# A change to a kernel

A Trainium2 kernel in raw Bass. Each change is traced through the code before it is run; then its result is given, and at the end why.

## The inputs

From the reference program:

~~~python
kernel_name = 'mk_lm_tower_d1_tok_ids256_r4_10e1e6'
~~~

The reference program's inputs, by name, type and shape:

~~~text
x: int32 [16, 512]
itok_BS_0_23: int32 [16, 512]
itok_BS_0_11: int32 [16, 512]
itok_BS_0_30: int32 [16, 512]
L0_tok_hw: float32 [4, 3]
L0_tok_ph: float32 [4, 3]
L0_tok_W1: float32 [24, 128]
L0_tok_b1: float32 [128]
L0_tok_W2: float32 [128, 64]
L0_tok_b2: float32 [64]
L0_tok_gamma: float32 [64]
L0_tok_beta: float32 [64]
L0_tok_Wres: float32 [24, 64]
L0_tok_bres: float32 [64]
L0_attn_Wq: float32 [512, 64]
L0_attn_Wk: float32 [64, 64]
L0_attn_Wv: float32 [64, 64]
L0_attn_Wo: float32 [64, 512]
L0_ffn_router_w1: float32 [64, 32]
L0_ffn_router_b1: float32 [32]
L0_ffn_router_w2: float32 [32, 6]
L0_ffn_router_b2: float32 [6]
L0_ffn_expert_w1: float32 [6, 64, 64]
L0_ffn_expert_b1: float32 [6, 64]
L0_ffn_expert_w2: float32 [6, 64, 64]
L0_ffn_expert_b2: float32 [6, 64]
L0_ffn_expert_w3: float32 [6, 64, 64]
L0_ffn_expert_b3: float32 [6, 64]
~~~

## The kernel

This version passes the check below. Parts that the changes do not touch are left out, as marked.

~~~python
import math
from contextlib import ExitStack
import numpy as np
import concourse.bass as bass
from concourse import mybir
B, S, C = 16, 512, 64
HEADS, KD = 8, 64
NE = 6
EP = NE // 2
HARM, PERIODS = 3, (7.0, 24.0, 12.0, 1.0)
FD = 2 * HARM * len(PERIODS)
FR = FD + 1
PAIRS = B // 2
TOK = 2 * S
HP = 2 * HEADS
HH = HP // 2
SLOTS = 4 * HP
PV_AT, MT_AT, TURN_AT = 13, 19, 22
GROUPS = 4
GCOL = B * S // GROUPS
LN_EPS = 1e-5
SCORE_SCALE = float(np.float32(1.0) / np.sqrt(KD // HEADS).astype(np.float32))
LAYOUT, WIDTH = {}, 0
for _name, _w in (("wv", 128), ("rw1", 128), ("e1", EP * 128), ("fourier", 7), ("wq", HEADS * 128),
                  ("wk", 128), ("wo", 4 * C), ("w1", 128), ("wres", 128), ("w2", C), ("gamma", C),
                  ("beta", C), ("rw2", NE), ("rb1", 1), ("e1b", EP), ("e2", EP * 128), ("e2b", EP),
                  ("e3", EP * 128), ("e3b", NE * C), ("ident", 128), ("rank", NE)):
    LAYOUT[_name] = (WIDTH, WIDTH + _w)
    WIDTH += _w
SPLIT = LAYOUT["e1"][1]
EARLY = LAYOUT["wq"][0]
P_H1, P_TOK, P_LNA, P_LNA2, P_LNB, P_LNB2 = (0, 2), (4, 6), 7, 10, 18, 21
P_T, P_V = (25, 27), (29, 31)
F_FIN, F_LN, F_LN2, F_T, F_R, F_L = 16, 17, 21, (25, 27), (29, 31), 33
F_GATE = 35
F_H1 = {(0, 0): 35, (0, 1): 36, (0, 2): 38, (1, 0): 43, (1, 1): 45, (1, 2): 46}
F_H2 = {(0, 0): 39, (0, 1): 41, (0, 2): 42, (1, 0): 48, (1, 1): 49, (1, 2): 51}
F_Y = (44, 46, 48, 50, 53, 55, 57, 59)
def tower(nc, ids, consts, out):
    F32, F32R, I32 = mybir.dt.float32, mybir.dt.float32r, mybir.dt.int32
    ALU, ACT, AX = mybir.AluOpType, mybir.ActivationFunctionType, mybir.AxisListType
    feat_dram = nc.dram_tensor("feat_scratch", (GROUPS, FR, GCOL), F32, kind="Internal").ap()
    ctx = ExitStack()
    with ctx:
        def sb(name, shape, dt=F32):
            return ctx.enter_context(nc.sbuf_tensor(name, shape, dt))
        def pb(name):
            return ctx.enter_context(nc.psum_tensor(name, [128, 512], F32))
        def sem(name):
            return ctx.enter_context(nc.semaphore(name))
        cst = sb("cst", [128, WIDTH])
        def k(name):
            return cst[:, LAYOUT[name][0]:LAYOUT[name][1]]
# ... lines 54 to 73 left out
        woz = sb("woz", [128, 2, 8, C])
        mt = sb("mt", [128, S])
        m = sb("m", [128, 2, 2, 4, HEADS, C])
        flat = m[:, :, :, :, :, :].rearrange("q a b j n c -> q (a b j n c)")
# ... lines 78 to 80 left out
        x2 = sb("x2", [128, 8, 2, C])
        xh = sb("xh", [128, TOK], F32R)
        xl = sb("xl", [128, TOK], F32R)
        rh = sb("rh", [128, TOK])
        gt = sb("gt", [128, 9, 8, NE])
        gs = sb("gs", [128, 10, 8])
        e1t = sb("e1t", [128, EP, S])
        e2t = sb("e2t", [128, EP, TOK])
        y = sb("y", [128, 2, NE, C])
# ... lines 90 to 92 left out
        m_bank, g_bank, r_bank, f_bank = pb("m_bank"), pb("g_bank"), pb("r_bank"), pb("f_bank")
# ... lines 94 to 97 left out
        (score, maxed, expd, rzd, wozd, pvd, mtd, turned_ps, mevd, gps, ghi, glo) = [
            sem(x) for x in ("score", "maxed", "expd", "rzd", "wozd", "pvd", "mtd", "turned_ps", "mevd", "gps", "ghi", "glo")]
        (h1_ps, h1_sb, tok_ps, tok_sb, h_sb, t_ps, kh_sb, kl_sb, v_ps, v_sb) = [
            sem(x) for x in ("h1_ps", "h1_sb", "tok_ps", "tok_sb", "h_sb", "t_ps", "kh_sb", "kl_sb", "v_ps", "v_sb")]
        ln_dve = [sem(f"ln_dve{n}") for n in range(3)]
        ln_pool = [sem(f"ln_pool{n}") for n in range(3)]
        (fin_ps, hatt_sb, x2t_ps, xh_sb, xl_sb, rh_ps, rh_sb, l_ps, gate, gate_act) = [
            sem(x) for x in ("fin_ps", "hatt_sb", "x2t_ps", "xh_sb", "xl_sb", "rh_ps", "rh_sb", "l_ps", "gate", "gate_act")]
        (e1_ps, e1_sb, e2_ps, e2_sb, y_ps, y_sb, y_pool, gated) = [
            sem(x) for x in ("e1_ps", "e1_sb", "e2_ps", "e2_sb", "y_ps", "y_sb", "y_pool", "gated")]
        LN_DVE, LN_POOL = 4, (6, 5, 5)
        GATE = 22
        def wait(eng, s, value):
            if isinstance(value, int) and value <= 0:
                return
            eng.wait_ge(s, value)
        block = ctx.enter_context(nc.Block())
        @block.sync
        def _(sp):
            sp.dma_start(ids_sb[:, :], ids).then_inc(load_ids, 16)
            sp.dma_start(cst[:, 0:EARLY], consts[:, 0:EARLY]).then_inc(load_cst, 16)
            sp.dma_start(cst[:, EARLY:], consts[:, EARLY:]).then_inc(load_cst2, 16)
            sp.wait_ge(feats, 1)
            for q in range(GROUPS):
                sp.dma_start(feat_dram[q, :, :], ang[32 * q:32 * q + FR, :]).then_inc(stored, 16)
            sp.wait_ge(stored, 16 * GROUPS)
            sp.wait_ge(feat_zero, 1)
            def fetch(i, grp, half):
                wait(sp, tok_ps, 2 * i)
                sp.dma_start(feat[0:FR, :], feat_dram[grp, :, half * TOK:(half + 1) * TOK]).then_inc(feat_in, 16)
            def store(i):
                sp.wait_ge(y_pool, 40 * i + 40)
                for b2 in range(2):
                    dst = out[2 * i + b2, :, :].rearrange("(h d) c -> d h c", d=KD)
                    sp.dma_start(dst, o[64 * b2:64 * b2 + 64, :, :]).then_inc(stored, 16)
            fetch(0, 0, 0)
            fetch(1, 0, 1)
            fetch(2, 1, 0)
            with sp.Fori(1, PAIRS - 3, 2) as i:
                fetch(i + 2, (i + 1) // 2, 1)
                store(i - 1)
                fetch(i + 3, (i + 3) // 2, 0)
                store(i)
            fetch(PAIRS - 1, GROUPS - 1, 1)
            for n in range(PAIRS - 4, PAIRS):
                store(n)
            sp.wait_ge(stored, 16 * GROUPS + 32 * PAIRS)
        @block.tensor
        def _(pe):
            wsl = {"wv": wsp[:, LAYOUT["wv"][0]:LAYOUT["wv"][1]],
                   "rw1": wsp[:, LAYOUT["rw1"][0]:LAYOUT["rw1"][1]],
                   "e1": wsp[:, LAYOUT["e1"][0]:LAYOUT["e1"][1]]}
            def both(dst, weights, high, low):
                pe.matmul(dst, weights, high, start=True, stop=False)
                return pe.matmul(dst, weights, low, start=False, stop=True)
            def scores(i, par, c):
                n, mm = c // 4, c % 4
                if mm == 0:
                    pe.wait_ge(glo, HP * i + n + 1)
                wait(pe, expd, SLOTS * i + c - 3)
                both(s_bank[mm][:, :], g[:, n % 2, mm * 128:(mm + 1) * 128],
                     kh[:, par, n // HEADS, :], kl[:, par, n // HEADS, :]).then_inc(score, 1)
            def queries(i, par, n):
                wait(pe, glo, HP * i + n)
                if n % 2 == 1:
                    wait(pe, mevd, HH * i + (n - 5) // 2)
                if n == 0:
                    wait(pe, kl_sb, 4 * i + 4)
                both(g_bank[:, :], qk[:, n % HEADS, :], kh[:, par, n // HEADS, :],
                     kl[:, par, n // HEADS, :]).then_inc(gps, 1)
            def pv(i, a, mm):
                if mm == 0:
                    pe.wait_ge(wozd, 2 * (HH * i + a) + 2)
                    wait(pe, mtd, HH * i + a)
                for hh in range(2):
                    last = pe.matmul(m_bank[64 * hh:64 * hh + 64, :], woz[:, a % 2, 4 * hh + mm, :],
                                     p[:, 8 * (a % 2) + 4 * hh + mm, :], start=(mm == 0), stop=(mm == 3))
                last.then_inc(pvd, 1)
            def turn(i, a, latest):
                pe.wait_ge(mtd, HH * i + a + 1)
                pe.wait_ge(glo, latest)
                for jj in range(4):
                    last = pe.transpose(g_bank[:, jj * 128:(jj + 1) * 128], mt[:, jj * 128:(jj + 1) * 128], k("ident"))
                last.then_inc(turned_ps, 1)
            def prep(kk, par, slot):
                for c in range(2):
                    if slot == P_H1[c]:
                        if c == 0:
                            pe.wait_ge(feat_in, 16 * kk + 16)
                        else:
                            pe.wait_ge(h1_sb, 2 * kk + 1)
                        pe.matmul(r_bank[:, :], k("w1"), feat[:, c * S:(c + 1) * S], start=True,
                                  stop=True).then_inc(h1_ps, 1)
                    if slot == P_TOK[c]:
                        pe.wait_ge(h1_sb, 2 * kk + 2)
                        if c:
                            pe.wait_ge(tok_sb, 2 * kk + 1)
                        for t in range(4):
                            cols = slice((4 * c + t) * 128, (4 * c + t + 1) * 128)
                            pe.matmul(r_bank[:, t * 128:(t + 1) * 128], feat[:, cols], k("wres"), start=True,
                                      stop=False, skip_group_check=True)
                            last = pe.matmul(r_bank[:, t * 128:t * 128 + C], h1t[:, cols], k("w2"), start=False,
                                             stop=True, skip_group_check=True)
                        last.then_inc(tok_ps, 1)
                    if slot == P_T[c]:
                        if c == 0:
                            pe.wait_ge(ln_pool[1], 5 * kk + 5)
                        else:
                            pe.wait_ge(kl_sb, 4 * kk + 2)
                        for t in range(4):
                            src = xn[:, 4 * c + t, :, :].rearrange("q a c -> q (a c)")
                            last = pe.transpose(r_bank[:, t * 128:(t + 1) * 128], src, k("ident"))
                        last.then_inc(t_ps, 1)
                    if slot == P_V[c]:
                        if c == 0:
                            pe.wait_ge(kl_sb, 4 * kk + 4)
                        else:
                            pe.wait_ge(v_sb, 4 * kk + 2)
                        def by_value_row(x):
                            return x[:, par, c, :].rearrange("q (a b) -> q b a", a=8)
                        both(r_bank[:, :], wsl["wv"], by_value_row(kh), by_value_row(kl)).then_inc(v_ps, 1)
            def ffn(i, par, slot):
                if slot == F_FIN:
                    pe.wait_ge(mevd, HH * i + HH)
                    for jj in range(4):
                        for b2 in range(2):
                            last = pe.matmul(f_bank[64 * b2:64 * b2 + 64, :], v[:, par, b2, jj, :],
                                             m[:, par, b2, jj, :, :], start=(jj == 0), stop=(jj == 3))
                    last.then_inc(fin_ps, 1)
                for c in range(2):
                    if slot == F_T[c]:
                        if c == 0:
                            pe.wait_ge(ln_pool[2], 5 * i + 5)
                        else:
                            pe.wait_ge(xl_sb, 2 * i + 1)
                        for t in range(4):
                            src = x2[:, 4 * c + t, :, :].rearrange("q a c -> q (a c)")
                            last = pe.transpose(f_bank[:, t * 128:(t + 1) * 128], src, k("ident"))
                        last.then_inc(x2t_ps, 1)
                    if slot == F_R[c]:
                        pe.wait_ge(xl_sb, 2 * i + 2)
                        if c:
                            pe.wait_ge(rh_sb, 2 * i + 1)
                        both(f_bank[:, :], wsl["rw1"], xh[:, c * S:(c + 1) * S],
                             xl[:, c * S:(c + 1) * S]).then_inc(rh_ps, 1)
                if slot == F_L:
                    pe.wait_ge(rh_sb, 2 * i + 2)
                    for t in range(8):
                        last = pe.matmul(f_bank[:, t * NE:(t + 1) * NE], rh[:, t * 128:(t + 1) * 128], k("rw2"),
                                         start=True, stop=True)
                    last.then_inc(l_ps, 1)
                for c in range(2):
                    for e in range(EP):
                        if slot == F_H1[c, e]:
                            if c == 0 and e == 0:
                                pe.wait_ge(gate, GATE * i + 2)
                            elif e:
                                pe.wait_ge(e1_sb, 6 * i + 3 * c + e)
                            else:
                                pe.wait_ge(e2_sb, 6 * i + 3)
                            both(f_bank[:, :], wsl["e1"][:, e * 128:(e + 1) * 128], xh[:, c * S:(c + 1) * S],
                                 xl[:, c * S:(c + 1) * S]).then_inc(e1_ps, 1)
                        if slot == F_H2[c, e]:
                            if e == 0:
                                pe.wait_ge(e1_sb, 6 * i + 3 * c + 3)
                            else:
                                pe.wait_ge(e2_sb, 6 * i + 3 * c + e)
                            pe.matmul(f_bank[:, :], k("e2")[:, e * 128:(e + 1) * 128], e1t[:, e, :], start=True,
                                      stop=True).then_inc(e2_ps, 1)
            def ffn_out(i, slot, prepped):
                for t in range(8):
                    if slot == F_Y[t]:
                        if t == 0:
                            if prepped:
                                pe.wait_ge(v_sb, 4 * (i + 2) + 4)
                            else:
                                wait(pe, y_sb, 8 * i)
                        else:
                            pe.wait_ge(y_sb, 8 * i + t)
                        if t % 4 == 0:
                            pe.wait_ge(e2_sb, 6 * i + 3 * (t // 4) + 3)
                        for e in range(EP):
                            last = pe.matmul(r_bank[:, e * 128:(e + 1) * 128], e2t[:, e, t * 128:(t + 1) * 128],
                                             k("e3")[:, e * 128:(e + 1) * 128], start=True, stop=True)
                        last.then_inc(y_ps, 1)
            def body(i, par, prev, nxt):
                for slot in range(SLOTS):
                    scores(i, par, slot)
                    if slot % 4 == 0 and (slot + 4 < SLOTS or nxt):
                        if slot + 4 < SLOTS:
                            queries(i, par, slot // 4 + 1)
                        else:
                            queries(i + 1, 1 - par, 0)
                    if slot % 2 == PV_AT % 2:
                        if slot >= PV_AT:
                            pv(i, (slot - PV_AT) // 8, (SLOTS + slot - PV_AT) % 8 // 2)
                        elif prev:
                            pv(i - 1, (SLOTS + slot - PV_AT) // 8, (SLOTS + slot - PV_AT) % 8 // 2)
                    if slot % 8 == TURN_AT % 8:
                        latest = HP * i + min(slot // 4 + 2, HP + nxt)
                        if slot >= TURN_AT:
                            turn(i, (slot - TURN_AT) // 8, latest)
                        elif prev:
                            turn(i - 1, (SLOTS + slot - TURN_AT) // 8, latest)
                    if nxt:
                        prep(i + 1, 1 - par, slot)
                    if prev:
                        ffn(i - 1, 1 - par, slot)
                        ffn_out(i - 1, slot, nxt)
            pe.wait_ge(load_cst, 16)
            pe.wait_ge(load_cst2, 16)
            for n in range(HEADS):
                pe.matmul(s_bank[n // 4][:, (n % 4) * 128:(n % 4 + 1) * 128], k("wq")[:, n * 128:(n + 1) * 128],
                          k("wk"), start=True, stop=True).then_inc(qk_ps, 1)
            pe.wait_ge(wsplit, 2)
            for slot in range(P_V[1] + 1):
                prep(0, 0, slot)
            pe.wait_ge(qk_lo, 2)
            queries(0, 0, 0)
            body(0, 0, False, True)
            with pe.Fori(1, PAIRS - 1, 2) as i:
                body(i, 1, True, True)
                body(i + 1, 0, True, True)
            body(PAIRS - 1, 1, True, False)
            for slot in range(SLOTS):
                if slot < PV_AT and slot % 2 == PV_AT % 2:
                    pv(PAIRS - 1, (SLOTS + slot - PV_AT) // 8, (SLOTS + slot - PV_AT) % 8 // 2)
                if slot < TURN_AT and slot % 8 == TURN_AT % 8:
                    turn(PAIRS - 1, (SLOTS + slot - TURN_AT) // 8, HP * PAIRS)
                ffn(PAIRS - 1, 1, slot)
                ffn_out(PAIRS - 1, slot, False)
        @block.scalar
        def _(act):
            def exps(i, c):
                act.wait_ge(maxed, SLOTS * i + c + 1)
                wait(act, pvd, 4 * (HH * i + c // 8 - 2) + c % 4 + 1)
                nc.scalar.activation(p[:, c % 16, :], s_bank[c % 4][:, :], ACT.Exp, bias=nmax[:, c % 16:c % 16 + 1],
                                     accum_out=z[:, c // 8 % 2, c % 8:c % 8 + 1]).then_inc(expd, 1)
            def queries_high(i, n):
                act.wait_ge(gps, HP * i + n + 1)
                nc.scalar.copy(g[:, n % 2, :], g_bank[:, :]).then_inc(ghi, 1)
            def copy_mt(i, a):
                act.wait_ge(pvd, 4 * (HH * i + a) + 4)
                nc.scalar.copy(mt[:, :], m_bank[:, :]).then_inc(mtd, 1)
            def copy_m(i, par, a):
                act.wait_ge(turned_ps, HH * i + a + 1)
                nc.scalar.copy(m[:, par, a // 4, :, 2 * (a % 4):2 * (a % 4) + 2, :].rearrange("q j n c -> q j (n c)"),
                               g_bank[:, :].rearrange("q (j c) -> q j c", j=4)).then_inc(mevd, 1)
            def head_pairs(i, par, slot, inner, prev):
                if slot % 8 == MT_AT % 8:
                    if slot >= MT_AT:
                        if inner:
                            copy_mt(i, (slot - MT_AT) // 8)
                    elif prev:
                        copy_mt(i - 1, (SLOTS + slot - MT_AT) // 8)
                if slot % 8 == TURN_AT % 8:
                    if slot >= TURN_AT:
                        if inner:
                            copy_m(i, par, (slot - TURN_AT) // 8)
                    elif prev:
                        copy_m(i - 1, 1 - par, (SLOTS + slot - TURN_AT) // 8)
            def prep(kk, par, slot):
                for c in range(2):
                    if slot == P_H1[c]:
                        act.wait_ge(h1_ps, 2 * kk + c + 1)
                        nc.scalar.activation(h1t[:, c * S:(c + 1) * S], r_bank[:, :], ACT.Relu).then_inc(h1_sb, 1)
                    if slot == P_T[c]:
                        act.wait_ge(t_ps, 2 * kk + c + 1)
                        for b2 in range(2):
                            nc.scalar.copy(keys(kh, par, b2, c), turned(b2)).then_inc(kh_sb, 1)
                    if slot == P_V[c]:
                        act.wait_ge(v_ps, 2 * kk + c + 1)
                        src = r_bank[:, :].rearrange("q (a b d) -> q a b d", b=2, d=C)
                        nc.scalar.copy(v[0:64, par, c, :, :], src[0:64, :, 0, :]).then_inc(v_sb, 1)
                        nc.scalar.copy(v[64:128, par, c, :, :], src[64:128, :, 1, :]).then_inc(v_sb, 1)
            def ffn(i, slot):
                for c in range(2):
                    if slot == F_T[c]:
                        act.wait_ge(x2t_ps, 2 * i + c + 1)
                        nc.scalar.copy(xh[:, c * S:(c + 1) * S], f_bank[:, :]).then_inc(xh_sb, 1)
                    if slot == F_R[c]:
                        act.wait_ge(rh_ps, 2 * i + c + 1)
                        nc.scalar.activation(rh[:, c * S:(c + 1) * S], f_bank[:, :], ACT.Relu,
                                             bias=k("rb1")).then_inc(rh_sb, 1)
                    for e in range(EP):
                        if slot == F_H1[c, e]:
                            act.wait_ge(e1_ps, 6 * i + 3 * c + e + 1)
                            nc.scalar.activation(e1t[:, e, :], f_bank[:, :], ACT.Relu,
                                                 bias=k("e1b")[:, e:e + 1]).then_inc(e1_sb, 1)
                if slot == F_GATE:
                    act.wait_ge(gate, GATE * i + 2)
                    nc.scalar.activation(gt[:, 1, :, :], gt[:, 0, :, :], ACT.Exp).then_inc(gate_act, 1)
                if slot == F_GATE + 5:
                    act.wait_ge(gate, GATE * i + 16)
                    nc.scalar.activation(gs[:, 7, :], gs[:, 6, :], ACT.Exp).then_inc(gate_act, 1)
            def body(i, par, prev, nxt):
                for slot in range(SLOTS):
                    exps(i, slot)
                    if slot % 4 == 0:
                        if slot + 4 < SLOTS:
                            queries_high(i, slot // 4 + 1)
                        elif nxt:
                            queries_high(i + 1, 0)
                    head_pairs(i, par, slot, True, prev)
                    if nxt:
                        prep(i + 1, 1 - par, slot)
                    if prev:
                        ffn(i - 1, slot)
            def keys(t, par, b2, c):
                return t[:, par, b2, :].rearrange("q (d hh) -> q d hh", d=8)[:, :, 32 * c:32 * c + 32].rearrange(
                    "q d (h e) -> q d h e", h=4)
            def turned(b2):
                return r_bank[:, :].rearrange("q (h b e d) -> q b d h e", h=4, b=2, e=8)[:, b2, :, :, :]
            act.wait_ge(angle, 9)
            nc.scalar.activation(turns[:, :], ang[:, :], ACT.Sin).then_inc(sine, 1)
            for q in range(2):
                act.wait_ge(qk_ps, 4 * q + 4)
                nc.scalar.activation(qk[:, 4 * q:4 * q + 4, :], s_bank[q][:, :].rearrange("q (n c) -> q n c", n=4),
                                     ACT.Copy, scale=SCORE_SCALE).then_inc(qk_hi, 1)
            for slot in range(P_V[1] + 2):
                prep(0, 0, slot)
            queries_high(0, 0)
            body(0, 0, False, True)
            with act.Fori(1, PAIRS - 1, 2) as i:
                body(i, 1, True, True)
                body(i + 1, 0, True, True)
            body(PAIRS - 1, 1, True, False)
            for slot in range(SLOTS):
                head_pairs(PAIRS, 0, slot, False, True)
                ffn(PAIRS - 1, slot)
        @block.vector
        def _(dve):
            def maxima(i, c):
                dve.wait_ge(score, SLOTS * i + c + 1)
                nc.vector.tensor_reduce(nmax[:, c % 16:c % 16 + 1], s_bank[c % 4][:, :], AX.X, ALU.max,
                                        negate=True).then_inc(maxed, 1)
            def queries_low(i, n):
                dve.wait_ge(ghi, HP * i + n + 1)
                nc.vector.tensor_tensor(g[64:128, n % 2, :], g_bank[64:128, :], g[64:128, n % 2, :].bitcast(F32),
                                        ALU.subtract).then_inc(glo, 1)
            def recip_sums(i, a):
                dve.wait_ge(expd, SLOTS * i + 8 * a + 8)
                nc.vector.reciprocal(rz[:, a % 2, :], z[:, a % 2, :]).then_inc(rzd, 1)
            def mean(n, i, x):
                nc.vector.tensor_reduce(st[n][:, 0, :], x, AX.X, ALU.add).then_inc(ln_dve[n], 1)
                dve.wait_ge(ln_dve[n], LN_DVE * i + 1)
                nc.vector.tensor_scalar(st[n][:, 1, :], st[n][:, 0, :], -1.0 / C, None,
                                        ALU.mult).then_inc(ln_dve[n], 1)
            def rstd(n, i):
                dve.wait_ge(ln_pool[n], LN_POOL[n] * i + 2)
                nc.vector.tensor_reduce(st[n][:, 2, :], sq[n][:, :, :], AX.X, ALU.add).then_inc(ln_dve[n], 1)
                dve.wait_ge(ln_dve[n], LN_DVE * i + 3)
                nc.vector.tensor_scalar(st[n][:, 3, :], st[n][:, 2, :], 1.0 / C, LN_EPS, ALU.mult,
                                        ALU.add).then_inc(ln_dve[n], 1)
            def keys(t, par, b2, c):
                return t[:, par, b2, :].rearrange("q (d hh) -> q d hh", d=8)[:, :, 32 * c:32 * c + 32].rearrange(
                    "q d (h e) -> q d h e", h=4)
            def turned(b2):
                return r_bank[:, :].rearrange("q (h b e d) -> q b d h e", h=4, b=2, e=8)[:, b2, :, :, :]
            def prep(kk, par, slot):
                for c in range(2):
                    if slot == P_TOK[c]:
                        dve.wait_ge(tok_ps, 2 * kk + c + 1)
                        nc.vector.tensor_copy(tok[:, 4 * c:4 * c + 4, :],
                                              r_bank[:, :].rearrange("q (t c) -> q t c", t=4)).then_inc(tok_sb, 1)
                    if slot == P_T[c]:
                        for b2 in range(2):
                            dve.wait_ge(kh_sb, 4 * kk + 2 * c + 2)
                            nc.vector.tensor_tensor(keys(kl, par, b2, c), turned(b2),
                                                    keys(kh, par, b2, c).bitcast(F32),
                                                    ALU.subtract).then_inc(kl_sb, 1)
                if slot == P_LNA:
                    dve.wait_ge(tok_sb, 2 * kk + 2)
                    mean(0, kk, tok[:, :, 0:C])
                if slot == P_LNA2:
                    rstd(0, kk)
                if slot == P_LNB:
                    dve.wait_ge(ln_pool[0], 6 * kk + 6)
                    nc.vector.scalar_tensor_tensor(out=h[:, par, :, :], in0=tok[:, :, C:], scalar=0.1,
                                                   in1=xc[0][:, :, :], op0=ALU.mult, op1=ALU.add).then_inc(h_sb, 1)
                    dve.wait_ge(h_sb, kk + 1)
                    mean(1, kk, h[:, par, :, :])
                if slot == P_LNB2:
                    rstd(1, kk)
            def bcast(x):
                return x.unsqueeze(2).to_broadcast([128, 8, NE])
            def gating(i, part):
                base = GATE * i
                def done(n, ins):
                    ins.then_inc(gate, 1)
                def after(n):
                    dve.wait_ge(gate, base + n)
                rank = k("rank").unsqueeze(1).to_broadcast([128, 8, NE])
                logits = f_bank[:, 0:8 * NE].rearrange("q (t e) -> q t e", t=8)
                G, V = (lambda n: gt[:, n, :, :]), (lambda n: gs[:, n, :])
                tt, red = nc.vector.tensor_tensor, nc.vector.tensor_reduce
                if part == 0:
                    dve.wait_ge(l_ps, i + 1)
# ... lines 496 to 530 left out
                if part == 5:
                    after(15)
                    done(17, tt(G(7), G(6), bcast(V(8)), ALU.is_equal))
                    dve.wait_ge(gate_act, 2 * i + 2)
                    done(18, nc.vector.tensor_scalar(V(9), V(7), 1.0, None, ALU.add))
                    after(18)
                    done(19, nc.vector.reciprocal(V(0), V(9)))
                    after(19)
                    done(20, tt(V(1), V(7), V(0), ALU.mult))
                if part == 6:
                    after(20)
                    tt(G(0), G(4), bcast(V(0)), ALU.mult).then_inc(gate, 1)
                    tt(G(1), G(7), bcast(V(1)), ALU.mult).then_inc(gate, 1)
                    after(22)
                    tt(G(8), G(0), G(1), ALU.add).then_inc(gated, 1)
            def ffn(i, par, slot):
                if slot == F_LN:
                    dve.wait_ge(fin_ps, i + 1)
                    nc.vector.tensor_tensor(hatt[:, :, :], h[:, par, :, :],
                                            f_bank[:, :].rearrange("q (t c) -> q t c", t=8),
                                            ALU.add).then_inc(hatt_sb, 1)
                    dve.wait_ge(hatt_sb, i + 1)
                    mean(2, i, hatt[:, :, :])
                if slot == F_LN2:
                    rstd(2, i)
                for c in range(2):
                    if slot == F_T[c]:
                        dve.wait_ge(xh_sb, 2 * i + c + 1)
                        nc.vector.tensor_tensor(xl[:, c * S:(c + 1) * S], f_bank[:, :],
                                                xh[:, c * S:(c + 1) * S].bitcast(F32),
                                                ALU.subtract).then_inc(xl_sb, 1)
                    for e in range(EP):
                        if slot == F_H2[c, e]:
                            dve.wait_ge(e2_ps, 6 * i + 3 * c + e + 1)
                            nc.vector.tensor_scalar(e2t[:, e, c * S:(c + 1) * S], f_bank[:, :],
                                                    k("e2b")[:, e:e + 1], 0.0, ALU.add, ALU.max).then_inc(e2_sb, 1)
                if slot == F_L + 1:
                    gating(i, 0)
                for part in range(1, 7):
                    if slot == F_GATE + part + (part > 4):
                        gating(i, part)
                for t in range(8):
                    if slot == F_Y[t]:
                        dve.wait_ge(y_ps, 8 * i + t + 1)
                        if t >= 2:
                            dve.wait_ge(y_pool, 40 * i + 5 * t - 5)
                        nc.vector.tensor_tensor(y[:, t % 2, :, :].rearrange("q e c -> q (e c)"), r_bank[:, 0:NE * C],
                                                k("e3b"), ALU.add).then_inc(y_sb, 1)
            def body(i, par, prev, nxt):
                for slot in range(SLOTS):
                    maxima(i, slot)
                    if slot % 4 == 1:
                        if slot + 4 < SLOTS:
                            queries_low(i, slot // 4 + 1)
                        elif nxt:
                            queries_low(i + 1, 0)
                    if slot % 8 == 1:
                        if slot >= 8:
                            recip_sums(i, slot // 8 - 1)
                        elif prev:
                            recip_sums(i - 1, HH - 1)
                    if nxt:
                        prep(i + 1, 1 - par, slot)
                    if prev:
                        ffn(i - 1, 1 - par, slot)
            def four(n):
                return cst[:, LAYOUT["fourier"][0] + n:LAYOUT["fourier"][0] + n + 1]
            period, harm, phase, quarter, shift, amp, one = (four(n) for n in range(7))
            two_pi = float(np.float32(2.0 * math.pi))
# ... lines 600 to 606 left out
            A, T = ang[:, :], turns[:, :]
            ts, stt = nc.vector.tensor_scalar, nc.vector.scalar_tensor_tensor
            nc.vector.memset(feat[:, :], 0.0).then_inc(feat_zero, 1)
            nc.vector.reciprocal(per_turn[:, :], period).then_inc(inverse, 1)
            dve.wait_ge(inverse, 1)
            ts(A, ids_sb[:, :], two_pi, per_turn[:, 0:1], ALU.mult, ALU.mult).then_inc(angle, 1)
# ... lines 613 to 624 left out
            ts(A, A, -pi, None, ALU.max).then_inc(angle, 1)
            nc.vector.tensor_copy(wsp[:, :], cst[:, 0:SPLIT]).then_inc(wsplit, 1)
            dve.wait_ge(wsplit, 1)
            nc.vector.tensor_tensor(wsp[64:128, :], cst[64:128, 0:SPLIT], wsp[64:128, :].bitcast(F32),
                                    ALU.subtract).then_inc(wsplit, 1)
            dve.wait_ge(sine, 1)
            ts(A, T, amp, one, ALU.mult, ALU.add).then_inc(feats, 1)
            for q in range(2):
                dve.wait_ge(qk_hi, q + 1)
                stt(out=qk[64:128, 4 * q:4 * q + 4, :].rearrange("q n c -> q (n c)"), in0=s_bank[q][64:128, :],
                    scalar=SCORE_SCALE, in1=qk[64:128, 4 * q:4 * q + 4, :].rearrange("q n c -> q (n c)").bitcast(F32),
                    op0=ALU.mult, op1=ALU.subtract).then_inc(qk_lo, 1)
            for slot in range(P_V[1] + 2):
                prep(0, 0, slot)
            queries_low(0, 0)
            body(0, 0, False, True)
            with dve.Fori(1, PAIRS - 1, 2) as i:
                body(i, 1, True, True)
                body(i + 1, 0, True, True)
            body(PAIRS - 1, 1, True, False)
            for slot in range(SLOTS):
                if slot == 1:
                    recip_sums(PAIRS - 1, HH - 1)
                ffn(PAIRS - 1, 1, slot)
        @block.gpsimd
        def _(pool):
            def over_sums(i, a):
                pool.wait_ge(rzd, HH * i + a + 1)
                for hh in range(2):
                    nc.gpsimd.tensor_tensor(woz[:, a % 2, 4 * hh:4 * hh + 4, :],
                                            k("wo").rearrange("q (m c) -> q m c", m=4),
                                            rz[:, a % 2, 4 * hh:4 * hh + 4].unsqueeze(2).to_broadcast([128, 4, C]),
                                            ALU.mult).then_inc(wozd, 1)
            def wide(x):
                return x.unsqueeze(2).to_broadcast([128, 8, C])
            def centre(n, i, x):
                pool.wait_ge(ln_dve[n], LN_DVE * i + 2)
                nc.gpsimd.tensor_tensor(xc[n][:, :, :], x, wide(st[n][:, 1, :]), ALU.add).then_inc(ln_pool[n], 1)
                pool.wait_ge(ln_pool[n], LN_POOL[n] * i + 1)
                nc.gpsimd.tensor_tensor(sq[n][:, :, :], xc[n][:, :, :], xc[n][:, :, :],
                                        ALU.mult).then_inc(ln_pool[n], 1)
            def normalise(n, i, *dsts):
                pool.wait_ge(ln_dve[n], LN_DVE * i + 4)
                nc.gpsimd.tensor_tensor(st[n][:, 4, :], st[n][:, 3, :], power[:, :], ALU.pow).then_inc(ln_pool[n], 1)
                pool.wait_ge(ln_pool[n], LN_POOL[n] * i + 3)
                for dst in dsts:
                    nc.gpsimd.tensor_tensor(dst, xc[n][:, :, :], wide(st[n][:, 4, :]),
                                            ALU.mult).then_inc(ln_pool[n], 1)
            def prep(kk, par, slot):
                if slot == P_LNA:
                    centre(0, kk, tok[:, :, 0:C])
                if slot == P_LNA2:
                    normalise(0, kk, xc[0][:, :, :])
                    pool.wait_ge(ln_pool[0], 6 * kk + 4)
                    for n, (w, op) in enumerate((("gamma", ALU.mult), ("beta", ALU.add))):
                        nc.gpsimd.tensor_tensor(xc[0][:, :, :], xc[0][:, :, :],
                                                k(w).unsqueeze(1).to_broadcast([128, 8, C]), op).then_inc(ln_pool[0], 1)
                        if n == 0:
                            pool.wait_ge(ln_pool[0], 6 * kk + 5)
                if slot == P_LNB:
                    centre(1, kk, h[:, par, :, :])
                if slot == P_LNB2:
                    normalise(1, kk, xn[:, :, 0, :], xn[:, :, 1, :])
            def ffn(i, slot):
                if slot == F_LN:
                    centre(2, i, hatt[:, :, :])
                if slot == F_LN2:
                    normalise(2, i, x2[:, :, 0, :], x2[:, :, 1, :])
                for t in range(8):
                    if slot == F_Y[t]:
                        base = 40 * i + 5 * t
                        if t == 0:
                            pool.wait_ge(gated, i + 1)
                            pool.wait_ge(stored, 16 * GROUPS + 32 * i)
                        pool.wait_ge(y_sb, 8 * i + t + 1)
                        yt, s2 = y[:, t % 2, :, :], ys[:, t % 2, :, :]
                        tt = nc.gpsimd.tensor_tensor
                        tt(yt, yt, gt[:, 8, t, :].unsqueeze(2).to_broadcast([128, NE, C]),
                           ALU.mult).then_inc(y_pool, 1)
                        pool.wait_ge(y_pool, base + 1)
                        tt(s2[:, 0:3, :], yt[:, 0:3, :], yt[:, 3:6, :], ALU.add).then_inc(y_pool, 1)
                        pool.wait_ge(y_pool, base + 2)
                        tt(s2[:, 3, :], s2[:, 0, :], s2[:, 1, :], ALU.add).then_inc(y_pool, 1)
                        tt(s2[:, 2, :], s2[:, 2, :], hatt[:, t, :], ALU.add).then_inc(y_pool, 1)
                        pool.wait_ge(y_pool, base + 4)
                        tt(o[:, t, :], s2[:, 2, :], s2[:, 3, :], ALU.add).then_inc(y_pool, 1)
            def body(i, par, prev, nxt):
                for slot in range(SLOTS):
                    if slot % 8 == 1:
                        if slot >= 8:
                            over_sums(i, slot // 8 - 1)
                        elif prev:
                            over_sums(i - 1, HH - 1)
                    if nxt:
                        prep(i + 1, 1 - par, slot)
                    if prev:
                        ffn(i - 1, slot)
# ... lines 722 to 735 left out
def laid_out(x):
    w = {n[3:]: np.asarray(a) for n, a in x.items() if n.startswith("L0_")}
    def rows(a):
        a = np.asarray(a, np.float32)
        a = a.reshape(a.shape[0], -1)
        return np.concatenate([a, np.zeros((128 - a.shape[0], a.shape[1]), np.float32)], 0)
    def every_row(a):
        return np.repeat(a.reshape(1, -1), 128, 0)
    def diagonal(a):
        d = np.zeros((EP, 2, a.shape[1], 2, a.shape[2]), np.float32)
        for e in range(2):
            d[:, e, :, e, :] = a[e::2]
        return d.transpose(1, 2, 0, 3, 4).reshape(2 * a.shape[1], -1)
    def cols(a):
        return a.reshape(EP, 2 * C).T
    parts = {}
    parts["wv"] = np.tile(w["attn_Wv"].T, (2, 2))
    r1 = np.tile(w["ffn_router_w1"], (2, 1))
    parts["rw1"] = np.concatenate([r1, np.zeros((128, 128 - r1.shape[1]), np.float32)], 1)
    parts["e1"] = np.tile(w["ffn_expert_w1"].transpose(1, 0, 2).reshape(C, -1), (2, 1))
    wq = w["attn_Wq"].reshape(HEADS, KD, C).transpose(1, 0, 2)
    parts["wq"] = rows(np.concatenate([wq, wq], 2))
    parts["wk"] = rows(np.tile(w["attn_Wk"], (1, 2)))
# ... lines 759 to 779 left out
    f[:FD, 1] = np.tile(np.repeat(np.arange(1, HARM + 1, dtype=np.float32), 2), n)
    f[:FD, 2] = np.repeat(w["tok_ph"].reshape(-1), 2)
    f[:FD, 3] = np.tile(np.array([0.0, 0.25], np.float32), n * HARM)
    f[:FD, 4] = np.tile(np.array([0.0, math.pi / 2], np.float32), n * HARM)
    f[:FD, 5] = np.repeat(w["tok_hw"].reshape(-1), 2)
    f[FD, 6] = 1.0
    parts["fourier"] = np.tile(f, (GROUPS, 1))
# ... lines 787 to 794 left out
def kernel(**inputs):
    import concourse.bacc as bacc
    from concourse.bass_utils import run_bass_kernel_spmd
    ids, consts = laid_out(inputs)
    nc = bacc.Bacc("TRN2", target_bir_lowering=False, num_devices=1)
    ids_d = nc.dram_tensor("ids", ids.shape, mybir.dt.from_np(ids.dtype), kind="ExternalInput").ap()
    cst_d = nc.dram_tensor("consts", consts.shape, mybir.dt.float32, kind="ExternalInput").ap()
    out_d = nc.dram_tensor("tower_out", (B, S, C), mybir.dt.float32, kind="ExternalOutput").ap()
    tower(nc, ids_d, cst_d, out_d)
    r = run_bass_kernel_spmd(nc, [{"ids": ids, "consts": consts}], core_ids=[0])
    return r.results[0]["tower_out"]
~~~

## The check

Each version is built for the chip and then run in the instruction-level simulator with its race detector on. The run must end, and the outputs must be finite and agree with the reference within bounds. A version can fail by a data race, a semaphore race, a deadlock, NaN or inf, wrong values, a read of memory that it has not written, or a refusal by the build. The simulator fills memory that was never written with NaN and refuses most reads of bytes that still belong to an earlier tile.

## Change 1, to the kernel above

~~~diff
--- before.py
+++ after.py
@@ -15,7 +15,7 @@
 HP = 2 * HEADS
 HH = HP // 2
 SLOTS = 4 * HP
-PV_AT, MT_AT, TURN_AT = 13, 19, 22
+PV_AT, MT_AT, TURN_AT = 12, 18, 23
 GROUPS = 4
 GCOL = B * S // GROUPS
 LN_EPS = 1e-5
@@ -29,13 +29,13 @@
     WIDTH += _w
 SPLIT = LAYOUT["e1"][1]
 EARLY = LAYOUT["wq"][0]
-P_H1, P_TOK, P_LNA, P_LNA2, P_LNB, P_LNB2 = (0, 2), (4, 6), 7, 10, 18, 21
-P_T, P_V = (25, 27), (29, 31)
+P_H1, P_TOK, P_LNA, P_LNA2, P_LNB, P_LNB2 = (2, 4), (6, 8), 9, 12, 20, 24
+P_T, P_V = (28, 30), (32, 33)
 F_FIN, F_LN, F_LN2, F_T, F_R, F_L = 16, 17, 21, (25, 27), (29, 31), 33
 F_GATE = 35
-F_H1 = {(0, 0): 35, (0, 1): 36, (0, 2): 38, (1, 0): 43, (1, 1): 45, (1, 2): 46}
-F_H2 = {(0, 0): 39, (0, 1): 41, (0, 2): 42, (1, 0): 48, (1, 1): 49, (1, 2): 51}
-F_Y = (44, 46, 48, 50, 53, 55, 57, 59)
+F_H1 = {(0, 0): 35, (0, 1): 37, (0, 2): 39, (1, 0): 41, (1, 1): 43, (1, 2): 45}
+F_H2 = {(0, 0): 38, (0, 1): 40, (0, 2): 42, (1, 0): 44, (1, 1): 46, (1, 2): 48}
+F_Y = (47, 49, 51, 53, 55, 57, 59, 61)
 def tower(nc, ids, consts, out):
     F32, F32R, I32 = mybir.dt.float32, mybir.dt.float32r, mybir.dt.int32
     ALU, ACT, AX = mybir.AluOpType, mybir.ActivationFunctionType, mybir.AxisListType
@@ -176,6 +176,7 @@
             def turn(i, a, latest):
                 pe.wait_ge(mtd, HH * i + a + 1)
                 pe.wait_ge(glo, latest)
+                wait(pe, mevd, HH * i + a)
                 for jj in range(4):
                     last = pe.transpose(g_bank[:, jj * 128:(jj + 1) * 128], mt[:, jj * 128:(jj + 1) * 128], k("ident"))
                 last.then_inc(turned_ps, 1)
@@ -216,7 +217,7 @@
                         def by_value_row(x):
                             return x[:, par, c, :].rearrange("q (a b) -> q b a", a=8)
                         both(r_bank[:, :], wsl["wv"], by_value_row(kh), by_value_row(kl)).then_inc(v_ps, 1)
-            def ffn(i, par, slot):
+            def ffn(i, par, slot, prepped):
                 if slot == F_FIN:
                     pe.wait_ge(mevd, HH * i + HH)
                     for jj in range(4):
@@ -249,29 +250,25 @@
                 for c in range(2):
                     for e in range(EP):
                         if slot == F_H1[c, e]:
-                            if c == 0 and e == 0:
-                                pe.wait_ge(gate, GATE * i + 2)
-                            elif e:
+                            if c or e:
                                 pe.wait_ge(e1_sb, 6 * i + 3 * c + e)
-                            else:
-                                pe.wait_ge(e2_sb, 6 * i + 3)
-                            both(f_bank[:, :], wsl["e1"][:, e * 128:(e + 1) * 128], xh[:, c * S:(c + 1) * S],
+                            elif prepped:
+                                pe.wait_ge(v_sb, 4 * (i + 2) + 4)
+                            both(r_bank[:, :], wsl["e1"][:, e * 128:(e + 1) * 128], xh[:, c * S:(c + 1) * S],
                                  xl[:, c * S:(c + 1) * S]).then_inc(e1_ps, 1)
                         if slot == F_H2[c, e]:
-                            if e == 0:
-                                pe.wait_ge(e1_sb, 6 * i + 3 * c + 3)
+                            pe.wait_ge(e1_sb, 6 * i + 3 * c + e + 1)
+                            if c or e:
+                                pe.wait_ge(e2_sb, 6 * i + 3 * c + e)
                             else:
-                                pe.wait_ge(e2_sb, 6 * i + 3 * c + e)
+                                pe.wait_ge(gate, GATE * i + 2)
                             pe.matmul(f_bank[:, :], k("e2")[:, e * 128:(e + 1) * 128], e1t[:, e, :], start=True,
                                       stop=True).then_inc(e2_ps, 1)
-            def ffn_out(i, slot, prepped):
+            def ffn_out(i, slot):
                 for t in range(8):
                     if slot == F_Y[t]:
                         if t == 0:
-                            if prepped:
-                                pe.wait_ge(v_sb, 4 * (i + 2) + 4)
-                            else:
-                                wait(pe, y_sb, 8 * i)
+                            pe.wait_ge(e1_sb, 6 * i + 6)
                         else:
                             pe.wait_ge(y_sb, 8 * i + t)
                         if t % 4 == 0:
@@ -283,7 +280,7 @@
             def body(i, par, prev, nxt):
                 for slot in range(SLOTS):
                     scores(i, par, slot)
-                    if slot % 4 == 0 and (slot + 4 < SLOTS or nxt):
+                    if slot % 4 == 1 and (slot + 4 < SLOTS or nxt):
                         if slot + 4 < SLOTS:
                             queries(i, par, slot // 4 + 1)
                         else:
@@ -302,8 +299,8 @@
                     if nxt:
                         prep(i + 1, 1 - par, slot)
                     if prev:
-                        ffn(i - 1, 1 - par, slot)
-                        ffn_out(i - 1, slot, nxt)
+                        ffn(i - 1, 1 - par, slot, nxt)
+                        ffn_out(i - 1, slot)
             pe.wait_ge(load_cst, 16)
             pe.wait_ge(load_cst2, 16)
             for n in range(HEADS):
@@ -324,8 +321,8 @@
                     pv(PAIRS - 1, (SLOTS + slot - PV_AT) // 8, (SLOTS + slot - PV_AT) % 8 // 2)
                 if slot < TURN_AT and slot % 8 == TURN_AT % 8:
                     turn(PAIRS - 1, (SLOTS + slot - TURN_AT) // 8, HP * PAIRS)
-                ffn(PAIRS - 1, 1, slot)
-                ffn_out(PAIRS - 1, slot, False)
+                ffn(PAIRS - 1, 1, slot, False)
+                ffn_out(PAIRS - 1, slot)
         @block.scalar
         def _(act):
             def exps(i, c):
@@ -336,20 +333,11 @@
             def queries_high(i, n):
                 act.wait_ge(gps, HP * i + n + 1)
                 nc.scalar.copy(g[:, n % 2, :], g_bank[:, :]).then_inc(ghi, 1)
-            def copy_mt(i, a):
-                act.wait_ge(pvd, 4 * (HH * i + a) + 4)
-                nc.scalar.copy(mt[:, :], m_bank[:, :]).then_inc(mtd, 1)
             def copy_m(i, par, a):
                 act.wait_ge(turned_ps, HH * i + a + 1)
                 nc.scalar.copy(m[:, par, a // 4, :, 2 * (a % 4):2 * (a % 4) + 2, :].rearrange("q j n c -> q j (n c)"),
                                g_bank[:, :].rearrange("q (j c) -> q j c", j=4)).then_inc(mevd, 1)
             def head_pairs(i, par, slot, inner, prev):
-                if slot % 8 == MT_AT % 8:
-                    if slot >= MT_AT:
-                        if inner:
-                            copy_mt(i, (slot - MT_AT) // 8)
-                    elif prev:
-                        copy_mt(i - 1, (SLOTS + slot - MT_AT) // 8)
                 if slot % 8 == TURN_AT % 8:
                     if slot >= TURN_AT:
                         if inner:
@@ -382,7 +370,7 @@
                     for e in range(EP):
                         if slot == F_H1[c, e]:
                             act.wait_ge(e1_ps, 6 * i + 3 * c + e + 1)
-                            nc.scalar.activation(e1t[:, e, :], f_bank[:, :], ACT.Relu,
+                            nc.scalar.activation(e1t[:, e, :], r_bank[:, :], ACT.Relu,
                                                  bias=k("e1b")[:, e:e + 1]).then_inc(e1_sb, 1)
                 if slot == F_GATE:
                     act.wait_ge(gate, GATE * i + 2)
@@ -393,7 +381,7 @@
             def body(i, par, prev, nxt):
                 for slot in range(SLOTS):
                     exps(i, slot)
-                    if slot % 4 == 0:
+                    if slot % 4 == 1:
                         if slot + 4 < SLOTS:
                             queries_high(i, slot // 4 + 1)
                         elif nxt:
@@ -438,6 +426,9 @@
             def recip_sums(i, a):
                 dve.wait_ge(expd, SLOTS * i + 8 * a + 8)
                 nc.vector.reciprocal(rz[:, a % 2, :], z[:, a % 2, :]).then_inc(rzd, 1)
+            def copy_mt(i, a):
+                dve.wait_ge(pvd, 4 * (HH * i + a) + 4)
+                nc.vector.tensor_copy(mt[:, :], m_bank[:, :]).then_inc(mtd, 1)
             def mean(n, i, x):
                 nc.vector.tensor_reduce(st[n][:, 0, :], x, AX.X, ALU.add).then_inc(ln_dve[n], 1)
                 dve.wait_ge(ln_dve[n], LN_DVE * i + 1)
@@ -579,11 +570,16 @@
             def body(i, par, prev, nxt):
                 for slot in range(SLOTS):
                     maxima(i, slot)
-                    if slot % 4 == 1:
+                    if slot % 4 == 2:
                         if slot + 4 < SLOTS:
                             queries_low(i, slot // 4 + 1)
                         elif nxt:
                             queries_low(i + 1, 0)
+                    if slot % 8 == MT_AT % 8:
+                        if slot >= MT_AT:
+                            copy_mt(i, (slot - MT_AT) // 8)
+                        elif prev:
+                            copy_mt(i - 1, (SLOTS + slot - MT_AT) // 8)
                     if slot % 8 == 1:
                         if slot >= 8:
                             recip_sums(i, slot // 8 - 1)
@@ -645,6 +641,8 @@
             for slot in range(SLOTS):
                 if slot == 1:
                     recip_sums(PAIRS - 1, HH - 1)
+                if slot < MT_AT and slot % 8 == MT_AT % 8:
+                    copy_mt(PAIRS - 1, (SLOTS + slot - MT_AT) // 8)
                 ffn(PAIRS - 1, 1, slot)
         @block.gpsimd
         def _(pool):
~~~

### Trace

1. Hunks in order.
- Constants: PV_AT 13→12, MT_AT 19→18, TURN_AT 22→23. The prep slots become 2,4 / 6,8 / 9 / 12 / 20 / 24 / 28,30 / 32,33. The F_H1, F_H2 and F_Y slots change.
- PE `turn`: adds `wait(pe, mevd, HH * i + a)`, touching g_bank.
- PE `ffn`: new argument `prepped`. H1 now writes r_bank instead of f_bank. The waits on gate, e1_sb, e2_sb and v_sb are rearranged.
- PE `ffn_out`: the t=0 wait is now e1_sb 6i+6.
- PE `body` and tail: queries run at slot%4==1; call signatures change.
- ACT: `copy_mt` removed, e1 relu reads r_bank, queries_high at slot%4==1.
- DVE: `copy_mt` added in body and tail, reading m_bank, writing mt and incrementing mtd; queries_low at slot%4==2.

2. Does the index arithmetic cover each head pair once? pv: slots 12..62 give a=0..6, with slots 60 and 62 as a=6, mm=0,1. In the next body slot 0 gives (52//8, 52%8//2)=(6,2), slot 2 (6,3), and slots 4..10 a=7. copy_mt: slots 18..58 give a=0..5, then slots 2 and 10 give 6 and 7. turn and copy_m: slots 23..63 give 0..5, then slots 7 and 15 give 6 and 7. The tails use the same expressions. Complete.

3. `latest` in turn. Slot 23: 5+2=7; queries issued by slot 21 are n=0..6, seven glo increments, the last on DVE slot 22. Slot 31: 9, with n=8 issued at slot 29. Slot 7 gives 3 (n=1 at slot 1, n=2 at slot 5), slot 15 gives 5. Slot 63: min(17, 16+nxt); slot 61 has issued queries(i+1, 0), so 17 is reachable, and without nxt it is 16. All counts match.

4. g_bank between a turn and the next query. turn(a) at slot 23+8a is followed by the query at slot 25+8a, n=7+2a, which waits mevd (n-5)//2=a+1. After slot 7 comes n=3 with HH*i-1, after slot 15 n=5 with HH*i, after slot 63 n=1 with HH*i-2. Each demands exactly the copy_m just started. In the tail there are no queries between turns 5, 6 and 7; the added mevd wait orders those.

5. Could DVE overwrite mt while turn(a-1) still reads it? On ACT, copy_mt used to follow copy_m; on DVE `dve.wait_ge(pvd, 4 * (HH * i + a) + 4)` stands. That count comes from pv(a,3) at slot 18+8a, after turn(a-1) at slot 15+8a on PE. The Trainium skill (TensorE page) states that matmuls start and complete in program order, so pvd implies the transposes are finished. For a=0 the pair is slot 15 and slot 18, and in the tail slot 7 and slot 10. Closed. m_bank: pv(a+1,0) waits mtd a+1, now raised by the DVE copy. An fp32 PSUM-to-SBUF tensor_copy is legal for DVE.

6. p reuse. exps(16+8a+mm) waits pvd 4a+mm+1, raised at PE slot 12+8a+2mm. Worst is exps(19) on slot 18; PE slot 18 needs only expd 15 and slot 17's glo, so no cycle. pv(0,0) at slot 12 needs wozd 2, from recip_sums and over_sums at slot 9. pv(6,0) at slot 60 uses slot 57; pv(7,0) at slot 4 uses slot 1.

7. Queries one slot later. scores slot 4 waits glo HP*i+2, produced by PE 1, ACT 1, DVE 2. g[n%2] is rewritten after gps of slot 4n-3, later than the scores of n-2 (last slot 4n-5). Holds.

8. r_bank is now shared by prep (slots 2–33), H1 (35–45) and y (47–61). Prep to H1: v_sb 4(i+2)+4, where ffn's i is body-1 and the prepared pair is body+1, so this is exactly the last value copy. H1 to H1: e1_sb 6i+3c+e, the preceding relu. H1 to y: e1_sb 6i+6. y to y: y_sb.

9. y(7) at slot 61 to the next prep H1 at slot 2: that write waits only feat_in. Does anything order DVE's read? scores(2) on PE waits expd SLOTS*i-1, meaning exps(62) of the previous body. That needed maxima(62), which DVE runs after the y add of slot 61. The skill gives DVE as strict FIFO. The chain closes, with no slot to spare: slot 1 would have needed only exps(61).

10. H1(0,0) with prepped False has no wait of its own. Last body: slot 35 follows many scores that wait on later exps. Tail: there are no scores, but pv(7,0) at slot 4 waits wozd, from rzd of `recip_sums(PAIRS - 1, HH - 1)` in the DVE tail, after slot 61's y add. Ordered. Its xh and xl were covered by xl_sb 2i+2 at F_R.

11. f_bank after the logits: the first writer is now H2(0,0), and it waits gate GATE*i+2. Part 0's reads are left out; the old first writer held at the same count. H2 then waits e2_sb for the earlier reader and e1_sb k+1 for its data. F_FIN next comes after y(4) waited e2_sb 6i+6.

12. e1t[e] rewrite: relu(1,e) at 41, 43, 45 waits an e1_ps increment that PE issues after H2(0,e) at 38, 40, 42. e2t: y(0) waits e2_sb 6i+3 and y(4) waits 6i+6; H2(1,2) at slot 48 precedes slot 55.

13. Parity buffers. LNB writes h[1-par] at slot 20, while F_LN reads the same parity at slot 17 earlier on DVE. v is rewritten at slots 32 and 33, after F_FIN at slot 16. kl for the next pair is ready at slot 30, before queries(i+1,0) at slot 61.

14. Cycles across queues? LN order on DVE is 9, 12, 17, 20, 21, 24, and pool follows the same order. DVE slot 2 copy_mt needs pv at PE slot 2; PE slot 7 needs DVE slot 2; ACT slot 7 needs PE slot 7. ACT slot 35 runs the relu, then waits gate 2 from DVE slot 34. y(0) on pool at slot 47 needs gated from slot 42 and the previous pair's store. Every wait points to the same slot's upstream work or an earlier slot. The prologue loops follow P_V[1]; the pool prologue is left out.

15. No fault follows from the printed lines. The riskiest access is prep's H1 write to r_bank at slot 2 after y(7), closed by `wait(pe, expd, SLOTS * i + c - 3)` through maxima(62). Next is mt on DVE, closed by the pvd wait. A pass is forecast.

Verdict before the run: it passes the check (chance of passing: 88 in 100).

### Result

The version passed the check.

## Why change 1 passed

A near version failed with a data race:

~~~text
PsumBankConflict: PSUM bank conflict (core 0): Activation READ(f_bank) and the earlier PE WRITE(f_bank) both use PSUM bank 7, partitions 0-31, and nothing orders them: the earlier instruction is PE instruction #523 and engine Activation is only synchronized with PE instructions through #518.
Prior Instruction I-1114 :  PE Matmult wait:S[gate]>=R[PE_tmp_1111] out=[dt.float32@f_bank_set:[[512, 128], [1, 512]]] in=[dt.float32@e1t_set:[[1536, 128], [1, 512]], dt.float32@cst_set+2513:[[3802, 128], [1, 128]]] start_tensor_calc=True stop_tensor_calc=True tile_size=(128, 128) tile_position=(0, 0)  update:S[e2_ps]++1
[cut]
~~~

From that version to this one:

~~~diff
--- before.py
+++ after.py
@@ -177,4 +177,5 @@
                 pe.wait_ge(mtd, HH * i + a + 1)
                 pe.wait_ge(glo, latest)
+                wait(pe, mevd, HH * i + a)
                 for jj in range(4):
                     last = pe.transpose(g_bank[:, jj * 128:(jj + 1) * 128], mt[:, jj * 128:(jj + 1) * 128], k("ident"))
@@ -370,5 +371,5 @@
                         if slot == F_H1[c, e]:
                             act.wait_ge(e1_ps, 6 * i + 3 * c + e + 1)
-                            nc.scalar.activation(e1t[:, e, :], f_bank[:, :], ACT.Relu,
+                            nc.scalar.activation(e1t[:, e, :], r_bank[:, :], ACT.Relu,
                                                  bias=k("e1b")[:, e:e + 1]).then_inc(e1_sb, 1)
                 if slot == F_GATE:
~~~

The easiest place to break is the bank split. H1 at slots 35, 37, 39, 41, 43, 45 now writes `r_bank`, while H2 at 38, 40, 42, 44, 46, 48 writes `f_bank`, so the two alternate. H2(0,0) waits only for `e1_sb` 6i+1 and `gate` GATE*i+2. Relu(0,1), which raises `e1_sb` to 6i+2, may still be running. That is safe because the relu reads `nc.scalar.activation(e1t[:, e, :], r_bank[:, :], ACT.Relu,`. The next writer of `r_bank` waits for that relu: each later H1 through `e1_sb` 6i+3c+e, and y(0) through 6i+6.

The near version kept `f_bank[:, :]` in that line. Its message has an Activation read of `f_bank` against a PE write fed by `e1t_set` that waits on `gate` and updates `e2_ps`. That write is H2(0,0). The reader is not printed; relu(0,1) is likely, since relu(0,0) is ordered by `e1_sb` 6i+1.

The kernel before the change also used `f_bank` for both. There, H2(0,0) waited for `e1_sb` 6i+3, which is all three relus.

The deciding rule comes from the message and the Trainium skill's PSUM page: two engines may not touch one bank and quadrant unordered.

On a chip. No chip run of this version is shown, and a pass in the simulator leaves that open.

The trace in hindsight. The forecast was right. Step 8 decided it, with step 11 for the other bank.

Step 6 is false in "needs only expd 15 and slot 17's glo": queries n=5 at slot 17 also waits `mevd` HH*i, from ACT slot 15. No cycle follows.

Step 9 is false in "no slot to spare: slot 1 would have needed only exps(61)": scores(0) already waits `glo` HP*i+1, which DVE raises in slot 62 of the previous body, after slot 61's y add. The close stands, with slack.

Step 11 rested on the left-out reads of gating part 0, and step 14 on the left-out pool prologue. The pass settles both for the simulator only.

To carry over. When a matmul's output moves to another PSUM bank and its consumer's wait is loosened, check that the consumer reads the new bank and that the next writer of each bank waits for that bank's last reader.
